# A change to a kernel

A Trainium2 kernel in Tile. Each change is traced through the code before it is run; then its result is given, and at the end why.

## The inputs

From the reference program:

~~~python
kernel_name = 'mk_recurrent_d1_jaxref_r2_63b9a3'
_drawn_inputs = setup_inputs
def setup_inputs(seed: int=0):
    np.random.seed(seed)
    _w = jnp.asarray
    def _L0_attn_setup():
        import jax, jax.numpy as jnp
        import numpy as np
        import math
        B, L, D, N = (8, 2048, 512, 16)
        key = jax.random.key(seed)
        k1, k2, k3, k4, k5, k6 = jax.random.split(key, 6)
        return {'x': jax.random.normal(k1, (B, L, D), dtype=jnp.float32), 'delta': jax.random.normal(k2, (D, N, 1), dtype=jnp.float32), 'alpha': jax.random.normal(k3, (D, N, 1), dtype=jnp.float32), 'beta': jax.random.normal(k4, (D, N, 1), dtype=jnp.float32), 'gamma': jax.random.normal(k5, (D, N), dtype=jnp.float32), 'omega': jax.random.normal(k6, (D,), dtype=jnp.float32)}
    _L0_attn_in = _L0_attn_setup()
    def _L0_ffn_setup():
        import jax, jax.numpy as jnp
        import numpy as np
        D_MODEL = 512
        NUM_EXPERTS = 8
        TOP_K = 2
        key = jax.random.key(seed)
        ks = jax.random.split(key, 5)
        scale = 1.0 / np.sqrt(D_MODEL)
        x = jax.random.normal(ks[0], (4, 1024, D_MODEL), dtype=jnp.float32)
        We = jax.random.uniform(ks[1], (NUM_EXPERTS, D_MODEL, D_MODEL), jnp.float32, -scale, scale)
        be = jax.random.uniform(ks[2], (NUM_EXPERTS, D_MODEL), jnp.float32, -scale, scale)
        Wg = jax.random.uniform(ks[3], (NUM_EXPERTS, D_MODEL), jnp.float32, -scale, scale)
        bg = jax.random.uniform(ks[4], (NUM_EXPERTS,), jnp.float32, -scale, scale)
        return {'x': x, 'We': We, 'be': be, 'Wg': Wg, 'bg': bg}
    _L0_ffn_in = _L0_ffn_setup()
    _d = {'L0_attn_x': _L0_attn_in['x'], 'L0_attn_delta': _L0_attn_in['delta'], 'L0_attn_alpha': _L0_attn_in['alpha'], 'L0_attn_beta': _L0_attn_in['beta'], 'L0_attn_gamma': _L0_attn_in['gamma'], 'L0_attn_omega': _L0_attn_in['omega'], 'L0_ffn_We': _L0_ffn_in['We'], 'L0_ffn_be': _L0_ffn_in['be'], 'L0_ffn_Wg': _L0_ffn_in['Wg'], 'L0_ffn_bg': _L0_ffn_in['bg']}
    _x0 = _d['L0_attn_x']
    _d['L0_attn_x'] = jax.random.normal(jax.random.fold_in(jax.random.key(seed), 1), (2, 4096, 512), dtype=_x0.dtype)
    del _x0
    return _d
def setup_inputs(seed=0):
    import zlib
    import numpy as np
    out = dict(_drawn_inputs(seed))
    spreads = {}
    factors = {'L0_ffn_be': 4.592}
    for name, (base, spread) in spreads.items():
        noise = np.random.default_rng([zlib.crc32(name.encode()), seed]).standard_normal(out[name].shape)
        drawn = base * np.exp(spread * noise) if base else spread * noise
        out[name] = jnp.asarray(drawn.astype(out[name].dtype))
    for name, factor in factors.items():
        out[name] = (out[name] * factor).astype(out[name].dtype)
    return out
~~~

## The kernel

This version passes the check below. Lines that stand in the diff are not repeated here, as marked.

~~~python
from contextlib import ExitStack
import concourse.bass as bass
import concourse.tile as tile
from concourse import mybir
from concourse.masks import make_identity
from concourse._compat import with_exitstack
FP = mybir.dt.float32
BF = mybir.dt.bfloat16
U32 = mybir.dt.uint32
I32 = mybir.dt.int32
AF = mybir.ActivationFunctionType
ALU = mybir.AluOpType
AX = mybir.AxisListType
# ... lines 14 to 21 stand in the diff
    tc: tile.TileContext,
    x: bass.AP,
    x_rev: bass.AP,
    params: bass.AP,
    omega: bass.AP,
    w_e: bass.AP,
    b_e: bass.AP,
    w_g: bass.AP,
    b_g: bass.AP,
    out: bass.AP,
    n_batch: int,
):
    nc = tc.nc
    C, _, D = x_rev.shape
    T = C * P
    NE = w_e.shape[0]
    KD = D // P
    N = params.shape[2] * P // D
    GD = P // N
    G = D // GD
    CB = C // n_batch
    NT = C + NE - 1
    QD = D // 4
    GQ = QD // GD
# ... lines 46 to 56 stand in the diff
    o_idx = [const.tile([P, NT], U32, name=f"o_idx{r}") for r in range(2)]
# ... lines 58 to 64 stand in the diff
        return ap.to_broadcast(list(shape))
    with ExitStack() as ab:
        abc = ab.enter_context(tc.tile_pool(name="ab_const", bufs=1))
        xn = big[:, 0:4, :].rearrange("p i (c d) -> p c i d", d=QD)
        xs = [big[:, i, :].rearrange("p (c d) -> p d c", d=QD) for i in range(4)]
        steps = abc.tile([P, P + 1], FP)
        carry = abc.tile([P, NP * n_batch, CB], FP)
        lnq = abc.tile([P, G], FP)
        q_chunk = abc.tile([P, G], FP)
        coef_p = abc.tile([P, G, NP], FP)
        stats = abc.tile([P, C, 4], FP)
# ... lines 76 to 82 stand in the diff
            steps, pattern=[[1, P + 1]], base=0, channel_multiplier=0,
            allow_small_or_imprecise_dtypes=True,
        )
        with ExitStack() as ph0:
            su = ph0.enter_context(tc.tile_pool(name="setup", bufs=1))
            xtp = ph0.enter_context(tc.tile_pool(name="xnT", bufs=2))
            ps_t = ph0.enter_context(tc.tile_pool(name="ps_t", bufs=3, space=PSUM))
            ps_k = ph0.enter_context(tc.tile_pool(name="ps_k", bufs=1, space=PSUM))
            ps_g = ph0.enter_context(tc.tile_pool(name="ps_g", bufs=2, space=PSUM))
            def late(i, n, m):
                return big[:, i, (C - n) * QD : (C - n) * QD + m]
            LC = 4
# ... lines 95 to 101 stand in the diff
            wg_sb = su.tile([P, KD, 32], FP)
            nc.gpsimd.memset(wg_sb, 0.0)
            nc.sync.dma_start(out=par, in_=params)
            nc.sync.dma_start(out=om, in_=omega)
            nc.sync.dma_start(out=wg_sb[:, :, 0:NE], in_=w_g)
            nc.sync.dma_start(out=gate_b, in_=b_g.to_broadcast([P, NE]))
            pa = su.tile([P, 2, G], FP)
            q = su.tile([P, G], FP)
            coef = su.tile([P, G], FP)
            nc.scalar.activation(pa, par[:, 0:2, :], AF.Sigmoid)
            nc.vector.tensor_mul(q, pa[:, 0, :], pa[:, 1, :])
            nc.vector.tensor_scalar(q, q, -1.0, 1.0, ALU.mult, ALU.add)
            nc.scalar.activation(lnq, q, AF.Ln)
            nc.vector.tensor_mul(coef, pa[:, 0, :], par[:, 2, :])
            nc.vector.scalar_tensor_tensor(
                coef, par[:, 3, :], float(N) ** -0.5, coef, ALU.mult, ALU.mult
            )
            own = su.tile([P, GD], FP)
            nc.gpsimd.memset(own, 1.0)
            nc.gpsimd.affine_select(
                out=own, in_=own, compare_op=ALU.is_ge, fill=0.0,
                base=0, pattern=[[-N, GD]], channel_multiplier=1,
            )
            nc.gpsimd.affine_select(
                out=own, in_=own, compare_op=ALU.is_ge, fill=0.0,
                base=N - 1, pattern=[[N, GD]], channel_multiplier=-1,
            )
            nc.gpsimd.memset(coef_w, 0.0)
            for a in range(NR):
                nc.gpsimd.tensor_tensor(
                    coef_w.rearrange("p (b a) j -> p a b j", a=NR)[:, a, :, a * GD : (a + 1) * GD],
                    bc(own.unsqueeze(1), P, G // NR, GD),
                    bc(coef.rearrange("p (b a) -> p a b", a=NR)[:, a, :].unsqueeze(2), P, G // NR, GD),
                    ALU.mult,
                )
            nc.gpsimd.memset(kp, 0.0)
            k_ps = ps_k.tile([P, KD, P], FP)
            for dt in range(KD):
                for h in range(2):
                    ex = ex_b[h].rearrange("p (j a t) -> p j a t", j=NR, a=2)
                    rates = lnq.rearrange("p (k j a) -> p k j a", k=KD, j=NR)[
                        :, dt, :, 2 * h : 2 * h + 2
                    ]
                    nc.gpsimd.tensor_tensor(
                        ex, bc(steps[:, 0:P].unsqueeze(1).unsqueeze(1), P, NR, 2, P),
                        bc(rates.unsqueeze(3), P, NR, 2, P), ALU.mult,
                    )
                    flat = ex.rearrange("p j a t -> p (j a t)")
                    nc.scalar.activation(flat, flat, AF.Exp)
                    for a in range(2):
                        for j in range(NR):
                            g = dt * 16 + j * 4 + 2 * h + a
                            nc.tensor.matmul(
                                k_ps[32 * j : 32 * j + 32, dt, :], coef_w[:, g, :], ex[:, j, a, :],
                                start=h == 0 and a == 0, stop=h == 1 and a == 1,
                            )
            nc.vector.tensor_copy(kp[:, :, P - 1 : 2 * P - 1], k_ps)
            nc.vector.tensor_add(kp[:, :, P - 1], kp[:, :, P - 1], om)
            nc.sync.dma_start(out=k_dram.rearrange("(dt p) m -> p dt m", p=P), in_=kp)
            nc.scalar.activation(q_chunk, lnq, AF.Exp, scale=float(P))
            own_p = su.tile([P, NP], FP)
            nc.gpsimd.tensor_add(own_p, own[:, 0:NP], own[:, NP : 2 * NP])
            for i in range(2, NR):
                nc.gpsimd.tensor_add(own_p, own_p, own[:, i * NP : (i + 1) * NP])
            nc.gpsimd.tensor_tensor(
                coef_p, bc(own_p.unsqueeze(1), P, G, NP), bc(coef.unsqueeze(2), P, G, NP), ALU.mult
            )
            nc.gpsimd.memset(carry, 1.0)
            nc.gpsimd.memset(carry[:, :, 0:1], 0.0)
            nc.gpsimd.memset(flip, 0.0)
            nc.gpsimd.affine_select(
                out=flip, in_=flip, compare_op=ALU.not_equal, fill=1.0,
                base=1 - P, pattern=[[1, P]], channel_multiplier=1,
# ... lines 175 to 182 stand in the diff
                    nc.vector.bn_stats(st[:, i, :], xt[:, i, :])
                    nc.vector.bn_aggr(stats[:, c + i, 2:4], st[:, i, :])
                rstd = stats[:, c : c + LC, 3]
                nc.scalar.activation(rstd, rstd, AF.Sqrt, bias=eps)
                nc.vector.reciprocal(rstd, rstd)
                xnT = xnT_b[c // LC % 2].rearrange("p (k c t) -> p k c t", k=KD, c=LC)
                for i in range(LC):
                    engine = nc.gpsimd if i == LC - 1 else nc.vector
                    engine.tensor_scalar(
                        xn[:, c + i, :, :], xt[:, i, :].rearrange("p (i d) -> p i d", d=QD),
                        stats[:, c + i, 2:3], stats[:, c + i, 3:4], ALU.subtract, ALU.mult,
                    )
                    pt = ps_t.tile([P, KD, P], FP, tag="pt")
                    for k in range(KD):
                        nc.tensor.transpose(pt[:, k, :], xn[:, c + i, k, :], ident)
                    nc.scalar.copy(xnT[:, :, i, :], pt)
                lq = ps_g.tile([P, P], FP, tag="lq")
                for k in range(KD):
                    for i in range(LC):
                        nc.tensor.matmul(
                            lq[32 * i : 32 * i + 32, :], wg_sb[:, k, :], xnT[:, k, i, :],
                            start=k == 0, stop=k == KD - 1,
                        )
                lqs = xtp.tile([P, P], FP, tag="lqs")
                nc.scalar.copy(lqs, lq)
                lt = ps_t.tile([P, LC, 32], FP, tag="pt")
                nc.tensor.transpose(lt.rearrange("p c j -> p (c j)"), lqs, ident)
                nc.vector.tensor_add(
# ... lines 211 to 226 stand in the diff
        )
        nc.gpsimd.iota(
# ... lines 229 to 237 stand in the diff
        nc.gpsimd.memset(mask[:, :, 0:1], 0.0)
        nc.gpsimd.memset(ones, 1.0)
        nc.gpsimd.memset(tri, 1.0)
        nc.gpsimd.affine_select(
            out=tri, in_=tri, compare_op=ALU.is_gt, fill=0.0,
            base=0, pattern=[[1, P]], channel_multiplier=-1,
        )
        ohs = [rtile("oh0", None, BF), rtile("oh1", None, BF)]
        tmp = rtile("tmp")
# ... lines 247 to 353 stand in the diff
        def load_toep(g):
# ... lines 355 to 394 stand in the diff
                    P, NS * NP, n_batch, CB - 1,
# ... lines 396 to 411 stand in the diff
            return pys
        def outputs(u, i, pys, toep):
            g = u * NS + i
            for r in range(NR):
                for d in range(NP):
# ... lines 417 to 423 stand in the diff
                        )
# ... lines 425 to 495 stand in the diff
            spare[region] = at + n * width
# ... lines 497 to 519 stand in the diff
            for before in puts:
                tc.declare_no_dep(
                    put.ins, before.ins, reason="each token has one slot: other rows"
                )
            puts.append(put)
        held_e = {}
        def experts_of(r, j, engine):
            n = 4
            key = (r, j // n, engine)
            if key not in held_e:
                j0 = j // n * n
                j1 = min(j0 + n, NT)
                _, held_e[key] = nc.values_load_multi_w_load_instructions(
                    e_idx[r][0:1, j0:j1], engines=[engine], min_val=0, max_val=NE - 1,
                    skip_runtime_bounds_check_because="a count of NE - 1 comparisons",
                )
            return held_e[key][j % n]
        work_list = [(r, j) for r in range(2) for j in range(NT)]
        def x_of(i):
            r, j = work_list[i]
            if r == 1 and j < FIRST:
                return x_b[j]
            return yx_b[i % len(yx_b)][:, D : 2 * D]
        def fetch(i):
            r, j = work_list[i]
            if r == 0 or j < FIRST:
                gather(x_of(i), x, x_idx[r][:, j : j + 1])
            if r == 1:
                gather(sg_b[j % len(sg_b)], s_dram[:, :], x_idx[r][:, j : j + 1])
# ... lines 549 to 632 stand in the diff
):
    import numpy as np
    import concourse.bacc as bacc
    from concourse.bass_utils import run_bass_kernel_spmd
    x = np.asarray(L0_attn_x)
    B, L, D = x.shape
    N = np.asarray(L0_attn_gamma).shape[-1]
    NE = np.asarray(L0_ffn_We).shape[0]
    C, KD = B * L // P, D // P
    def by_state(a):
        return np.asarray(a).reshape(D * N // P, P).T
    arrays = {
        "x": x.reshape(C * P, D),
        "x_rev": x.reshape(C, P, D)[:, ::-1, :],
        "params": np.stack(
            [by_state(a) for a in (L0_attn_delta, L0_attn_alpha, L0_attn_beta, L0_attn_gamma)],
            axis=1,
        ),
        "omega": np.asarray(L0_attn_omega).reshape(KD, P).T,
        "w_e": np.asarray(L0_ffn_We).transpose(0, 2, 1),
        "b_e": np.asarray(L0_ffn_be).reshape(1, NE, D),
        "w_g": np.asarray(L0_ffn_Wg).T.reshape(KD, P, NE).transpose(1, 0, 2),
        "b_g": np.asarray(L0_ffn_bg).reshape(1, NE),
    }
    arrays = {f"in_{k}": np.ascontiguousarray(a) for k, a in arrays.items()}
    nc = bacc.Bacc("TRN2", target_bir_lowering=False, num_devices=1)
    args = [
        nc.dram_tensor(k, a.shape, mybir.dt.from_np(a.dtype), kind="ExternalInput").ap()
        for k, a in arrays.items()
    ]
    args.append(nc.dram_tensor("out_0", (C * P, D), FP, kind="ExternalOutput").ap())
    with tile.TileContext(nc) as tc:
        tile_ssm_then_moe(tc, *args, n_batch=B)
    r = run_bass_kernel_spmd(nc, [arrays], core_ids=[0])
    return r.results[0]["out_0"].reshape(B, L, D)
~~~

## The check

Each version is built for the chip and then run in the instruction-level simulator with its race detector on. The run must end, and the outputs must be finite and agree with the reference within bounds. A version can fail by a data race, a semaphore race, a deadlock, NaN or inf, wrong values, a read of memory that it has not written, or a refusal by the build. The simulator fills memory that was never written with NaN and refuses most reads of bytes that still belong to an earlier tile. Tile gives a tile its slot at its first write; tiles of one tag take their slots in the order in which the code first writes them, while other ready work may be reordered; a deadlock over slots is found when the kernel is built. The race detector takes semaphore waits and drains, with what follows from them, as order. Queue order serves between TensorE's matmuls and transposes, except in the row-tile case below; on another engine it does not order a compute instruction's write after an earlier compute instruction's read, whatever the distance. It also counts as data races, when nothing orders them, two engines on one PSUM bank and 32-partition quadrant, reads included; two matmuls from different row tiles of one tiling mode into one bank and quadrant; and two Pool instructions in which different Q7 cores both read or both write the same 16 partitions, the cores being counted from each operand's start partition. A wait on an engine's compute instruction covers its earlier compute instructions. Most reads of SBUF or PSUM bytes last written under another tensor's name are refused, padding included.

## Change 1, to the kernel above

~~~diff
--- before.py
+++ after.py
@@ -14,8 +14,30 @@
 P = 128
 EPS = 1e-5
 SX = 4
-AHEAD = 5
+AHEAD = 6
 NOWHERE = float(1 << 20)
+class InOrder:
+    def __init__(self, tc):
+        self.tc = tc
+        self.last = {}
+        self.info = mybir.DependencyInfo(
+            mybir.DependencyClass.NoSync, mybir.DependencyReason.SCHED_ONLY
+        )
+        for name in ("tensor", "vector", "scalar", "gpsimd", "sync"):
+            setattr(self, name, InOrderEngine(self, getattr(tc.nc, name)))
+    def follow(self, made):
+        before = self.last.get(made.ins.engine)
+        if before is not None:
+            self.tc.add_manual_dep(made.ins, before.name, self.info, reason="in order")
+        self.last[made.ins.engine] = made.ins
+        return made
+class InOrderEngine:
+    def __init__(self, order, engine):
+        self.order = order
+        self.engine = engine
+    def __getattr__(self, name):
+        make = getattr(self.engine, name)
+        return lambda *args, **kwargs: self.order.follow(make(*args, **kwargs))
 @with_exitstack
 def tile_ssm_then_moe(
     ctx: ExitStack,
@@ -46,11 +68,13 @@
     NR = 4
     NP = GD // NR
     NS = 4
+    TB = 4
     PSUM = bass.MemoryType.PSUM
     const = ctx.enter_context(tc.tile_pool(name="const", bufs=1))
     dram = ctx.enter_context(tc.tile_pool(name="dram", bufs=1, space=bass.MemoryType.DRAM))
     k_dram = dram.tile([D, 2 * P], FP)
     s_dram = dram.tile([T, D + SX], FP)
+    slot_dram = [dram.tile([NT * P, 1], FP, name=f"slot{r}") for r in range(2)]
     yx_dram = dram.tile([T, 2 * D], FP)
     ident = const.tile([P, P], FP)
     x_idx = [const.tile([P, NT], U32, name=f"x_idx{r}") for r in range(2)]
@@ -58,7 +82,8 @@
     e_idx = [const.tile([P, NT], I32, name=f"e_idx{r}") for r in range(2)]
     make_identity(nc, ident)
     eps = const.tile([P, 1], FP)
-    sm = const.tile([P, 4, 12], FP)
+    io = InOrder(tc)
+    sm = const.tile([P, 6, 12], FP)
     nc.gpsimd.memset(eps, EPS)
     big = const.tile([P, 5, QD * C], FP)
     def bc(ap, *shape):
@@ -76,7 +101,7 @@
         gate_b = abc.tile([P, NE], FP)
         flip = abc.tile([P, P], FP)
         logits = abc.tile([P, C, NE], FP)
-        ldk = ab.enter_context(tc.tile_pool(name="toep", bufs=3))
+        ldk = ab.enter_context(tc.tile_pool(name="toep", bufs=TB))
         state = ab.enter_context(tc.tile_pool(name="state", bufs=1))
         work = ab.enter_context(tc.tile_pool(name="ab_work", bufs=2))
         nc.gpsimd.iota(
@@ -95,7 +120,7 @@
             xt_b = [big[:, 4, i * LC * D : (i + 1) * LC * D] for i in range(3)]
             ex_b = [big[:, 4, (3 * LC + 2 * i) * D : (3 * LC + 2 * i + 2) * D] for i in range(2)]
             coef_w = late(0, 16, G * 32).rearrange("p (g j) -> p g j", j=32)
-            xnT_b = [su.tile([P, KD * LC * P], FP, name="xnT"), late(2, 16, KD * LC * P)]
+            xnT_b = [late(2, 16, KD * LC * P), late(3, 16, KD * LC * P)]
             kp = late(1, 8, KD * 2 * P).rearrange("p (k m) -> p k m", k=KD)
             par = su.tile([P, 4, G], FP)
             om = su.tile([P, KD], FP)
@@ -175,8 +200,8 @@
             )
             for c in range(0, C, LC):
                 if c == C - 24:
-                    xnT_b[1] = big[:, 4, 3 * LC * D : 4 * LC * D]
-                xt = xt_b[c // LC % 3].rearrange("p (c d) -> p c d", d=D)
+                    xt_b, xnT_b = xt_b[0:2], [xt_b[2], big[:, 4, 3 * LC * D : 4 * LC * D]]
+                xt = xt_b[c // LC % len(xt_b)].rearrange("p (c d) -> p c d", d=D)
                 nc.sync.dma_start(out=xt, in_=x_rev[c : c + LC].rearrange("c p d -> p c d"))
                 st = xtp.tile([P, LC, 6], FP, tag="st")
                 for i in range(LC):
@@ -211,16 +236,14 @@
                     logits[:, c : c + LC, :], lt[:, :, 0:NE], bc(gate_b.unsqueeze(1), P, LC, NE)
                 )
         rt = ab.enter_context(tc.tile_pool(name="route", bufs=1))
-        rt2 = ab.enter_context(tc.tile_pool(name="route2", bufs=2))
         def rtile(name, shape=None, dt=FP):
             return rt.tile(shape or [P, C, NE], dt, name=name)
         iota_e = rtile("iota_e", [P, NE])
-        iota_s = rtile("iota_s", [P, P], BF)
         iota_f = rtile("iota_f", [P, P])
         mask = rtile("mask", [P, NE, C], BF)
         tri = rtile("tri", [P, P], BF)
         ones = rtile("ones", [P, P], BF)
-        back = rtile("back", [P, 1])
+        token = rtile("token", [P, C])
         nc.gpsimd.iota(
             iota_e, pattern=[[1, NE]], base=-NE, channel_multiplier=0,
             allow_small_or_imprecise_dtypes=True,
@@ -229,9 +252,8 @@
             iota_f, pattern=[[1, P]], base=0, channel_multiplier=0,
             allow_small_or_imprecise_dtypes=True,
         )
-        nc.gpsimd.tensor_copy(iota_s, iota_f)
         nc.gpsimd.iota(
-            back, pattern=[[1, 1]], base=P - 1, channel_multiplier=-1,
+            token, pattern=[[P, C]], base=P - 1, channel_multiplier=-1,
             allow_small_or_imprecise_dtypes=True,
         )
         nc.gpsimd.memset(mask, 1.0)
@@ -247,107 +269,100 @@
         tmp2 = logits
         tops = [rtile("top0", [P, C]), rtile("top1", [P, C])]
         first = rtile("first", [P, C])
-        lo = [rtile(f"lo{r}", [P, C]) for r in range(2)]
-        hi = [rtile(f"hi{r}", [P, C]) for r in range(2)]
-        i32 = rtile("i32", [P, 2, C], I32)
+        slots = [rtile(f"slots{r}", [P, C], U32) for r in range(2)]
         te = rtile("te", [P, 5, NE])
         te_i = rtile("te_i", [P, NE], I32)
-        ef = rtile("ef", [P, 2, NT])
-        ts = rtile("ts", [P, 2, NT])
+        ef = rtile("ef", [P, NT])
+        by_slot = rtile("by_slot", [P, P])
+        nc.gpsimd.memset(ef, NOWHERE)
+        for r in range(2):
+            nc.sync.dma_start(out=slot_dram[r].rearrange("(p j) o -> p (j o)", j=NT), in_=ef)
         def top2():
             for r in range(2):
                 top, oh = tops[r], ohs[r]
-                nc.vector.tensor_reduce(top, logits, AX.X, ALU.max)
-                nc.vector.tensor_tensor(
+                io.vector.tensor_reduce(top, logits, AX.X, ALU.max)
+                io.vector.tensor_tensor(
                     oh, logits, bc(top.unsqueeze(2), P, C, NE), ALU.is_equal
                 )
-                nc.vector.scalar_tensor_tensor(
+                io.vector.scalar_tensor_tensor(
                     tmp, oh, -float(NE), bc(iota_e.unsqueeze(1), P, C, NE), ALU.mult, ALU.add
                 )
-                nc.vector.tensor_reduce(first, tmp, AX.X, ALU.min)
-                nc.vector.tensor_scalar(first, first, float(NE), None, ALU.add)
-                nc.vector.tensor_tensor(
+                io.vector.tensor_reduce(first, tmp, AX.X, ALU.min)
+                io.vector.tensor_scalar(first, first, float(NE), None, ALU.add)
+                io.vector.tensor_tensor(
                     oh, bc(iota_e.unsqueeze(1), P, C, NE), bc(first.unsqueeze(2), P, C, NE),
                     ALU.is_equal,
                 )
                 if r == 0:
-                    nc.vector.scalar_tensor_tensor(
+                    io.vector.scalar_tensor_tensor(
                         logits, oh, -3.0e38, logits, ALU.mult, ALU.add
                     )
-            nc.vector.tensor_sub(first, tops[0], tops[1])
-            nc.scalar.activation(stats[:, :, 0], first, AF.Sigmoid)
-            nc.scalar.activation(stats[:, :, 1], first, AF.Sigmoid, scale=-1.0)
-        def positions(r, ps_r):
-            oh = ohs[r]
-            flat = oh.rearrange("p c e -> p (c e)")
-            pre = ps_r.tile([P, C, NE], FP, tag="rt", name=f"pre{r}")
-            tot = ps_r.tile([P, C, NE], FP, tag="tot", name=f"tot{r}")
-            nc.tensor.matmul(tot.rearrange("p c e -> p (c e)"), ones, flat, start=True, stop=True)
-            nc.tensor.matmul(pre.rearrange("p c e -> p (c e)"), tri, flat, start=True, stop=True)
-            by_e = tmp.rearrange("p c e -> p (c e)").rearrange("p (e c) -> p e c", e=NE)
-            upto = tmp2.rearrange("p c e -> p (c e)").rearrange("p (e c) -> p e c", e=NE)
-            nc.vector.tensor_copy(by_e, tot.rearrange("p c e -> p e c"))
-            nc.vector.tensor_tensor_scan(
+            io.vector.tensor_sub(first, tops[0], tops[1])
+            io.scalar.activation(stats[:, :, 0], first, AF.Sigmoid)
+            io.scalar.activation(stats[:, :, 1], first, AF.Sigmoid, scale=-1.0)
+        by_e = tmp.rearrange("p c e -> p (c e)").rearrange("p (e c) -> p e c", e=NE)
+        upto = tmp2.rearrange("p c e -> p (c e)").rearrange("p (e c) -> p e c", e=NE)
+        def count(r):
+            tot = ps_r.tile([P, C, NE], FP, tag="rt", name=f"tot{r}")
+            io.tensor.matmul(
+                tot.rearrange("p c e -> p (c e)"), ones, ohs[r].rearrange("p c e -> p (c e)"),
+                start=True, stop=True,
+            )
+            io.vector.tensor_copy(by_e, tot.rearrange("p c e -> p e c"))
+            io.vector.tensor_tensor_scan(
                 upto.rearrange("p e c -> p (e c)"), mask.rearrange("p e c -> p (e c)"),
                 by_e.rearrange("p e c -> p (e c)"), 0.0, ALU.mult, ALU.add,
             )
             n_t, ends, starts, one = (te[:, i, :] for i in range(4))
-            nc.vector.tensor_scalar(te_i, upto[:, :, C - 1], float(P - 1), None, ALU.add)
-            nc.vector.tensor_scalar(te_i, te_i, 7, None, ALU.arith_shift_right)
-            nc.vector.tensor_copy(n_t, te_i)
-            nc.vector.memset(one, 1.0)
-            nc.vector.tensor_tensor_scan(ends, one, n_t, 0.0, ALU.mult, ALU.add)
-            nc.vector.tensor_sub(starts, ends, n_t)
-            nc.vector.tensor_scalar(starts, starts, float(P), None, ALU.mult)
-            nc.vector.memset(ef[:, 0, :], 0.0)
+            io.vector.tensor_scalar(te_i, upto[:, :, C - 1], float(P - 1), None, ALU.add)
+            io.vector.tensor_scalar(te_i, te_i, 7, None, ALU.arith_shift_right)
+            io.vector.tensor_copy(n_t, te_i)
+            io.vector.memset(one, 1.0)
+            io.vector.tensor_tensor_scan(ends, one, n_t, 0.0, ALU.mult, ALU.add)
+            io.vector.tensor_sub(starts, ends, n_t)
+            io.vector.tensor_scalar(starts, starts, float(P), None, ALU.mult)
+            io.vector.memset(ef, 0.0)
             for e in range(NE - 1):
-                nc.vector.scalar_tensor_tensor(
-                    ef[:, 0, :], iota_f[:, 0:NT], ends[:, e : e + 1], ef[:, 0, :],
-                    ALU.is_ge, ALU.add,
-                )
-            nc.vector.tensor_copy(e_idx[r], ef[:, 0, :])
-            nc.vector.tensor_sub(upto, upto, by_e)
-            nc.vector.tensor_add(upto, upto, bc(starts.unsqueeze(2), P, NE, C))
-            nc.vector.tensor_add(tmp, pre, upto.rearrange("p e c -> p c e"))
-            nc.vector.tensor_mul(tmp, tmp, oh)
-            nc.vector.tensor_reduce(first, tmp, AX.X, ALU.add)
-            nc.vector.tensor_copy(i32[:, 0, :], first)
-            nc.vector.tensor_scalar(i32[:, 1, :], i32[:, 0, :], 127, None, ALU.bitwise_and)
-            nc.vector.tensor_copy(lo[r], i32[:, 1, :])
-            nc.vector.tensor_scalar(i32[:, 1, :], i32[:, 0, :], 7, None, ALU.arith_shift_right)
-            nc.vector.tensor_copy(hi[r], i32[:, 1, :])
-        def table_step(r, c, tab):
-            at = rt2.tile([P, P], BF, tag="at")
-            nc.vector.tensor_scalar(at, iota_s, lo[r][:, c : c + 1], None, ALU.is_equal)
-            val = rt2.tile([P, 2, NT], BF, tag="val")
-            vals = [float(c + 1), back]
-            for f in range(2):
-                nc.vector.tensor_scalar(
-                    val[:, f, :], iota_s[:, 0:NT], hi[r][:, c : c + 1], vals[f],
-                    ALU.is_equal, ALU.mult,
-                )
-            nc.tensor.matmul(
-                tab.rearrange("p f j -> p (f j)"), at,
-                val.rearrange("p f j -> p (f j)"), start=c == 0, stop=c == C - 1,
-            )
-        def table_end(r, tab):
-            nc.vector.tensor_copy(ts, tab)
-            row, none = ef[:, 0, :], ef[:, 1, :]
-            nc.vector.scalar_tensor_tensor(
-                row, ts[:, 0, :], float(P), ts[:, 1, :], ALU.mult, ALU.add
-            )
-            nc.vector.tensor_scalar(
-                x_idx[r], row, float(-P), 0.0, ALU.add, ALU.max
-            )
-            nc.vector.tensor_scalar(
-                none, ts[:, 0, :], 0.0, NOWHERE + P, ALU.is_equal, ALU.mult
-            )
-            nc.vector.scalar_tensor_tensor(
-                o_idx[r], row, float(-P), none, ALU.add, ALU.add
-            )
+                io.vector.scalar_tensor_tensor(
+                    ef, iota_f[:, 0:NT], ends[:, e : e + 1], ef, ALU.is_ge, ALU.add
+                )
+            io.vector.tensor_copy(e_idx[r], ef)
+            io.vector.tensor_sub(upto, upto, by_e)
+            io.vector.tensor_add(upto, upto, bc(starts.unsqueeze(2), P, NE, C))
+        def place(r):
+            pre = ps_r.tile([P, C, NE], FP, tag="rt", name=f"pre{r}")
+            io.tensor.matmul(
+                pre.rearrange("p c e -> p (c e)"), tri, ohs[r].rearrange("p c e -> p (c e)"),
+                start=True, stop=True,
+            )
+            io.vector.tensor_add(tmp, pre, upto.rearrange("p e c -> p c e"))
+            io.vector.tensor_mul(tmp, tmp, ohs[r])
+            io.vector.tensor_reduce(first, tmp, AX.X, ALU.add)
+            io.vector.tensor_copy(slots[r], first)
+        kept = {0: [], 1: []}
+        def tell(r, c):
+            put = io.gpsimd.indirect_dma_start(
+                out=slot_dram[r][:, :],
+                out_offset=bass.IndirectOffsetOnAxis(ap=slots[r][:, c : c + 1], axis=0),
+                in_=token[:, c : c + 1], in_offset=None, bounds_check=NT * P - 1, oob_is_err=False,
+            )
+            for before in kept[r]:
+                tc.declare_no_dep(put.ins, before.ins, reason="each token has its own slot")
+            kept[r].append(put)
+        def read_slots(r):
+            get = io.sync.dma_start(
+                out=by_slot[0:NT, :], in_=slot_dram[r].rearrange("(j p) o -> j (p o)", p=P)
+            )
+            data = mybir.DependencyInfo(mybir.DependencyClass.Sync, mybir.DependencyReason.DATA)
+            for put in kept[r]:
+                tc.add_manual_dep(get.ins, put.ins.name, data, reason="all slots are told")
+        def index(r):
+            ts = ps_r.tile([P, NT], FP, tag="rt", name=f"ts{r}")
+            io.tensor.transpose(ts, by_slot[0:NT, :], ident[0:NT, 0:NT])
+            io.vector.tensor_copy(o_idx[r], ts)
+            io.vector.tensor_scalar(x_idx[r], ts, float(T - 1), None, ALU.min)
         ps_w = ab.enter_context(tc.tile_pool(name="ps_w", bufs=1, space=PSUM))
-        ps_h = ab.enter_context(tc.tile_pool(name="ps_h", bufs=1, space=PSUM))
-        ps_y = ab.enter_context(tc.tile_pool(name="ps_y", bufs=NR, space=PSUM))
+        ps_y = ab.enter_context(tc.tile_pool(name="ps_y", bufs=NR + 2, space=PSUM))
         ps_r = ab.enter_context(tc.tile_pool(name="ps_r", bufs=1, space=PSUM))
         adds = state.tile([P, NS * NP, n_batch, CB], FP)
         nc.gpsimd.memset(adds[:, :, :, 0:1], 0.0)
@@ -355,40 +370,45 @@
             chans = slice(g * GD, (g + 1) * GD)
             toep = ldk.tile([P, GD, P], FP, tag="toep")
             src = k_dram[chans, 0:P]
-            nc.sync.dma_start(
+            io.sync.dma_start(
                 out=toep,
                 in_=bass.AP(src.tensor, src.offset, [[1, P], [2 * P, GD], [1, P]]),
             )
             return toep
-        def states(u):
+        def powers_of(u):
             gs = slice(u * NS, (u + 1) * NS)
             powers = work.tile([P, NS, P + 1], FP, tag="powers")
-            nc.gpsimd.tensor_tensor(
+            io.gpsimd.tensor_tensor(
                 powers, bc(steps.unsqueeze(1), P, NS, P + 1),
                 bc(lnq[:, gs].unsqueeze(2), P, NS, P + 1), ALU.mult,
             )
-            nc.scalar.activation(powers, powers, AF.Exp)
+            io.scalar.activation(powers, powers, AF.Exp)
             decay = work.tile([P, NS, NP * C], FP, tag="decay", bufs=1)
-            nc.gpsimd.tensor_tensor(
+            io.gpsimd.tensor_tensor(
                 decay, bc(carry.rearrange("p s c -> p (s c)").unsqueeze(1), P, NS, NP * C),
                 bc(q_chunk[:, gs].unsqueeze(2), P, NS, NP * C), ALU.mult,
             )
-            pw = ps_w.tile([P, NS, P], FP)
+            return powers, decay
+        def turn_powers(u, powers):
+            pw = ps_w.tile([P, NS, P], FP, tag="hw")
             for i in range(NS):
-                nc.tensor.transpose(pw[:, i, :], powers[:, i, 0:P], ident)
+                io.tensor.transpose(pw[:, i, :], powers[:, i, 0:P], ident)
             w = work.tile([P, NS, P], FP, tag="w", bufs=1)
-            nc.vector.tensor_copy(w, pw)
-            ph = ps_h.tile([P, NS, NP, C], FP)
+            io.vector.tensor_copy(w, pw)
+            return w
+        def states(u, w, decay):
+            gs = slice(u * NS, (u + 1) * NS)
+            ph = ps_w.tile([P, NS, NP, C], FP, tag="hw")
             for i in range(NS):
                 g = u * NS + i
                 for r in range(NR):
                     at = g % GQ * GD + r * NP
-                    nc.tensor.matmul(
+                    io.tensor.matmul(
                         ph[32 * r : 32 * r + 32, i, :, :], w[:, i, 32 * r : 32 * r + 32],
                         xs[g // GQ][:, at : at + NP, :], start=True, stop=True,
                     )
             by_seq = ph.rearrange("p i d (b c) -> p (i d) b c", b=n_batch)
-            nc.vector.tensor_mul(
+            io.vector.tensor_mul(
                 adds[:, :, :, 1:CB], by_seq[:, :, :, 0 : CB - 1],
                 bc(
                     coef_p[:, gs, :].rearrange("p g d -> p (g d)").unsqueeze(2).unsqueeze(3),
@@ -396,16 +416,16 @@
                 ),
             )
             s = work.tile([P, NS, NP, C], FP, tag="s")
-            nc.vector.tensor_tensor_scan(
+            io.vector.tensor_tensor_scan(
                 s.rearrange("p i d c -> p (i d c)"), decay.rearrange("p i c -> p (i c)"),
                 adds.rearrange("p d b c -> p (d b c)"), 0.0, ALU.mult, ALU.add,
             )
-            return powers, s
+            return s
         def outputs_begin(u, powers, s):
             pys = [ps_y.tile([P, NS, NP, C], FP, tag="py", name=f"py{r}") for r in range(NR)]
             for i in range(NS):
                 for r in range(NR):
-                    nc.tensor.matmul(
+                    io.tensor.matmul(
                         pys[r][:, i, :, :], powers[32 * r : 32 * r + 32, i, 1 : P + 1],
                         s[32 * r : 32 * r + 32, i, :, :], start=i == 0, stop=False,
                     )
@@ -417,7 +437,7 @@
                     ch = r * NP + d
                     for h in range(2):
                         half = slice(h * P // 2, (h + 1) * P // 2)
-                        nc.tensor.matmul(
+                        io.tensor.matmul(
                             pys[r][half, i, d, :], toep[:, ch, half],
                             xs[g // GQ][:, g % GQ * GD + ch, :],
                             start=False, stop=i == NS - 1 and d == NP - 1,
@@ -425,71 +445,89 @@
         def outputs_end(u, sq, pys):
             to = sq.rearrange("p c (s i r d) -> p s r i d c", i=NS, r=NR, d=NP)
             for r in range(NR):
-                nc.scalar.copy(to[:, u * NS % GQ // NS, r], pys[r])
+                copy = io.scalar.copy if r < NR - 1 else io.vector.tensor_copy
+                copy(to[:, u * NS % GQ // NS, r], pys[r])
         def keep_stats():
             ps = ps_r.tile([P, C, 4], FP, tag="rt", name="ps_stats")
-            nc.tensor.matmul(
+            io.tensor.matmul(
                 ps.rearrange("p c v -> p (c v)"), flip, stats.rearrange("p c v -> p (c v)"),
                 start=True, stop=True,
             )
             sf = tmp.rearrange("p c e -> p (c e)")[:, 0 : 4 * C].rearrange("p (c v) -> p c v", v=4)
-            nc.vector.tensor_copy(sf, ps)
-            nc.sync.dma_start(
+            io.vector.tensor_copy(sf, ps)
+            io.sync.dma_start(
                 out=s_dram[:, D : D + 4].rearrange("(c p) v -> p c v", p=P), in_=sf
             )
-        todo = []
-        tabs = {}
-        def open_table(r):
-            tabs[r] = ps_r.tile([P, 2, NT], FP, tag="tot", name=f"tab{r}")
-        todo.append([top2])
-        todo.append([lambda: positions(0, ps_r)])
-        todo.append([keep_stats])
-        todo.append([lambda: open_table(0)])
-        for c in range(0, C, 4):
-            todo.append([lambda c=c, i=i: table_step(0, c + i, tabs[0]) for i in range(4)])
-        todo.append([lambda: table_end(0, tabs[0])])
-        todo.append([lambda: positions(1, ps_r)])
-        todo.append([lambda: open_table(1)])
-        for c in range(0, C, 4):
-            todo.append([lambda c=c, i=i: table_step(1, c + i, tabs[1]) for i in range(4)])
-        todo.append([lambda: table_end(1, tabs[1])])
         w_all = big[:, 1:3, :].rearrange("p i (e k d) -> p (i e) k d", k=KD, d=D)
-        def load_experts(half):
-            for e in range(half * NE // 2, (half + 1) * NE // 2):
-                nc.sync.dma_start(out=w_all[:, e], in_=w_e[e].rearrange("(k p) h -> p k h", p=P))
-        held = states(0)
-        sq = None
+        def load_expert(e, half):
+            ks = slice(half * KD // 2, (half + 1) * KD // 2)
+            io.sync.dma_start(
+                out=w_all[:, e, ks], in_=w_e[e].rearrange("(k p) h -> p k h", p=P)[:, ks]
+            )
+        NC = 8
+        def store(qi, part):
+            cs = slice(part * C // NC, (part + 1) * C // NC)
+            io.sync.dma_start(
+                out=s_dram[:, D * qi // 4 : D * (qi + 1) // 4].rearrange(
+                    "(c p) d -> p c d", p=P
+                )[:, cs],
+                in_=sq_of(qi)[:, cs],
+            )
+        def sq_of(qi):
+            return big[:, (4, 0, 4, 0)[qi], :].rearrange("p (c d) -> p c d", d=QD)
+        between = {}
+        def at(n, f, *args):
+            between.setdefault(n, []).append((f, args))
+        at(0, top2)
+        for r in range(2):
+            at(3 + 4 * r, count, r)
+            at(5 + 4 * r, place, r)
+            for c in range(C):
+                at(6 + 22 * r + c // 3, tell, r, c)
+            at(31 + 22 * r, read_slots, r)
+            at(35 + 22 * r, index, r)
+        at(12, keep_stats)
+        for e in range(NE):
+            for half in range(2):
+                at(GQ * 2 + 1 + 4 * e + 2 * half, load_expert, e, half)
+        for qi in range(3):
+            for part in range(NC):
+                at(GQ * (qi + 1) + 2 + part, store, qi, part)
+        toeps = {g: load_toep(g) for g in range(TB - 1)}
+        powers, decay, s_in = {}, {}, {}
+        for u in range(2):
+            powers[u], decay[u] = powers_of(u)
+            s_in[u] = states(u, turn_powers(u, powers[u]), decay[u])
         for u in range(G // NS):
-            if u * NS % GQ == 0:
-                qi = u * NS // GQ
-                sq = big[:, (4, 0, 4, 0)[qi], :].rearrange("p (c d) -> p c d", d=QD)
-                if qi >= 2:
-                    load_experts(qi - 2)
-            ahead = states(u + 1) if (u + 1) * NS < G else None
-            pys = outputs_begin(u, *held)
+            pys = outputs_begin(u, powers.pop(u), s_in.pop(u))
+            ahead = u + 2 if (u + 2) * NS < G else None
             for i in range(NS):
-                toep = load_toep(u * NS + i)
-                if todo:
-                    for f in todo.pop(0):
-                        f()
-                outputs(u, i, pys, toep)
-            outputs_end(u, sq, pys)
-            held = ahead
-            if (u + 1) * NS % GQ == 0:
-                nc.sync.dma_start(
-                    out=s_dram[:, qi * QD : (qi + 1) * QD].rearrange("(c p) d -> p c d", p=P),
-                    in_=sq,
-                )
-        while todo:
-            for f in todo.pop(0):
-                f()
+                g = u * NS + i
+                if g + TB - 1 < G:
+                    toeps[g + TB - 1] = load_toep(g + TB - 1)
+                if ahead and i == 0:
+                    powers[ahead], decay[ahead] = powers_of(ahead)
+                if ahead and i == 2:
+                    w = turn_powers(ahead, powers[ahead])
+                outputs(u, i, pys, toeps.pop(g))
+                for f, args in between.pop(g, []):
+                    f(*args)
+            if ahead:
+                s_in[ahead] = states(ahead, w, decay[ahead])
+            outputs_end(u, sq_of(u * NS // GQ), pys)
+        assert not between, between
+        io.sync.dma_start(
+            out=big[:, 4, 0 : NE * D].rearrange("p (e d) -> p e d", d=D),
+            in_=b_e.to_broadcast([P, NE, D]),
+        )
+        for part in range(NC):
+            store(3, part)
     with ExitStack() as cc:
         mp = cc.enter_context(tc.tile_pool(name="more", bufs=1))
         ps_t = cc.enter_context(tc.tile_pool(name="ps_t2", bufs=2, space=PSUM))
         ps_e = cc.enter_context(tc.tile_pool(name="ps_e", bufs=4, space=PSUM))
         w_sb = big[:, 1:3, :].rearrange("p i (e k d) -> p (i e) k d", k=KD, d=D)
         be_sb = big[:, 4, 0 : NE * D].rearrange("p (e d) -> p e d", d=D)
-        nc.sync.dma_start(out=be_sb, in_=b_e.to_broadcast([P, NE, D]))
         spare = {4: NE * D, 3: 0, 0: 0}
         def buffers(n, region, width):
             at = spare[region]
@@ -497,23 +535,24 @@
             assert spare[region] <= QD * C
             return [big[:, region, at + i * width : at + (i + 1) * width] for i in range(n)]
         FIRST = AHEAD + 1
-        xn_b = buffers(2, 4, D) + buffers(1, 3, D)
-        xnT_b = buffers(2, 4, D) + buffers(1, 3, D)
-        yx_b = buffers(2, 4, 2 * D) + buffers(4, 3, 2 * D)
-        yx_b += [mp.tile([P, 2 * D], FP, name=f"yx{i}") for i in range(3)]
-        sg_b = buffers(5, 3, D + SX) + [mp.tile([P, D + SX], FP, name=f"sg{i}") for i in range(3)]
+        def more(n, width, name):
+            return [mp.tile([P, width], FP, name=f"{name}{i}") for i in range(n)]
+        xn_b = buffers(2, 4, D) + more(1, D, "xn")
+        xnT_b = buffers(2, 4, D) + more(2, D, "xnT")
+        yx_b = buffers(2, 4, 2 * D) + buffers(5, 3, 2 * D) + more(4, 2 * D, "yx")
+        sg_b = buffers(4, 3, D + SX) + more(6, D + SX, "sg")
         y_b = buffers(4, 0, D)
-        g_b = buffers(4, 0, D)
+        g_b = buffers(3, 0, D)
         o_b = buffers(4, 0, D)
-        x_b = buffers(4, 0, D) + [mp.tile([P, D], FP, name=f"x{i}") for i in range(FIRST - 4)]
+        x_b = buffers(5, 0, D) + more(FIRST - 5, D, "x")
         def gather(to, of, idx):
-            nc.gpsimd.indirect_dma_start(
+            io.gpsimd.indirect_dma_start(
                 out=to, out_offset=None, in_=of,
                 in_offset=bass.IndirectOffsetOnAxis(ap=idx, axis=0),
             )
         puts = []
         def scatter(to, r, j, of):
-            put = nc.gpsimd.indirect_dma_start(
+            put = io.gpsimd.indirect_dma_start(
                 out=to, out_offset=bass.IndirectOffsetOnAxis(ap=o_idx[r][:, j : j + 1], axis=0),
                 in_=of, in_offset=None, bounds_check=T - 1, oob_is_err=False,
             )
@@ -549,84 +588,114 @@
         def fetch_first(i):
             r, j = work_list[i]
             gather(yx_b[i % len(yx_b)], yx_dram[:, :], x_idx[r][:, j : j + 1])
+        def mean_of(i):
+            m = sm[:, i % 6, :]
+            io.vector.bn_stats(m[:, 0:6], x_of(i))
+            io.vector.bn_aggr(m[:, 6:8], m[:, 0:6])
+            io.scalar.activation(m[:, 8:9], m[:, 7:8], AF.Sqrt, bias=eps)
         def normalise(i):
             r, j = work_list[i]
             if r == 0:
-                m = sm[:, i % 4, :]
-                nc.vector.bn_stats(m[:, 0:6], x_of(i))
-                nc.vector.bn_aggr(m[:, 6:8], m[:, 0:6])
-                nc.scalar.activation(m[:, 8:9], m[:, 7:8], AF.Sqrt, bias=eps)
-                nc.vector.reciprocal(m[:, 8:9], m[:, 8:9])
+                m = sm[:, i % 6, :]
+                io.vector.reciprocal(m[:, 8:9], m[:, 8:9])
                 mean, rstd = m[:, 6:7], m[:, 8:9]
             else:
                 sg = sg_b[j % len(sg_b)]
                 mean, rstd = sg[:, D + 2 : D + 3], sg[:, D + 3 : D + 4]
-            nc.vector.tensor_scalar(
+            io.vector.tensor_scalar(
                 xn_b[i % len(xn_b)], x_of(i), mean, rstd, ALU.subtract, ALU.mult
             )
         def turn(i):
             xn = xn_b[i % len(xn_b)]
             pt = ps_t.tile([P, KD, P], FP)
             for k in range(KD):
-                nc.tensor.transpose(pt[:, k, :], xn[:, k * P : (k + 1) * P], ident)
-            nc.scalar.copy(xnT_b[i % len(xnT_b)], pt.rearrange("p k t -> p (k t)"))
+                io.tensor.transpose(pt[:, k, :], xn[:, k * P : (k + 1) * P], ident)
+            io.scalar.copy(xnT_b[i % len(xnT_b)], pt.rearrange("p k t -> p (k t)"))
         def expert(i):
             r, j = work_list[i]
             e = experts_of(r, j, mybir.EngineType.PE)
             xnT = xnT_b[i % len(xnT_b)]
             pe = ps_e.tile([P, D], FP, tag="pe")
             for k in range(KD):
-                nc.tensor.matmul(
+                io.tensor.matmul(
                     pe, xnT[:, k * P : (k + 1) * P],
                     w_sb[:, bass.ds(e, 1), k, :].rearrange("p e d -> p (e d)"),
                     start=k == 0, stop=k == KD - 1,
                 )
             return pe
-        def combine(i, pe):
+        def bias_of(i):
             r, j = work_list[i]
             e = experts_of(r, j, mybir.EngineType.DVE)
-            be = be_sb[:, bass.ds(e, 1), :].rearrange("p e d -> p (e d)")
+            return be_sb[:, bass.ds(e, 1), :].rearrange("p e d -> p (e d)")
+        def weights_of(i):
+            sg = sg_b[work_list[i][1] % len(sg_b)]
+            return sg[:, D : D + 1], sg[:, D + 1 : D + 2]
+        def end_first(i, pe):
+            r, j = work_list[i]
             yx = yx_b[i % len(yx_b)]
-            if r == 0:
-                nc.vector.tensor_add(yx[:, 0:D], pe, be)
-                scatter(yx_dram[:, :], r, j, yx)
-                return
-            sg = sg_b[j % len(sg_b)]
-            w1, w2 = sg[:, D : D + 1], sg[:, D + 1 : D + 2]
+            io.vector.tensor_add(yx[:, 0:D], pe, bias_of(i))
+            scatter(yx_dram[:, :], r, j, yx)
+        def take_first(i):
+            w1, w2 = weights_of(i)
+            io.scalar.activation(
+                y_b[i % len(y_b)], yx_b[i % len(yx_b)][:, 0:D], AF.Copy, scale=w1
+            )
+        def add_bias(i):
+            w1, w2 = weights_of(i)
             y = y_b[i % len(y_b)]
-            nc.scalar.activation(y, yx[:, 0:D], AF.Copy, scale=w1)
-            nc.vector.scalar_tensor_tensor(y, be, w2, y, ALU.mult, ALU.add)
-            nc.vector.scalar_tensor_tensor(y, pe, w2, y, ALU.mult, ALU.add)
-            nc.scalar.activation(g_b[i % len(g_b)], y, AF.Silu)
+            io.vector.scalar_tensor_tensor(y, bias_of(i), w2, y, ALU.mult, ALU.add)
+        def add_expert(i, pe):
+            w1, w2 = weights_of(i)
+            y = y_b[i % len(y_b)]
+            io.vector.scalar_tensor_tensor(y, pe, w2, y, ALU.mult, ALU.add)
+            io.scalar.activation(g_b[i % len(g_b)], y, AF.Silu)
         def put_out(i):
             r, j = work_list[i]
             g, o = g_b[i % len(g_b)], o_b[i % len(o_b)]
-            nc.vector.tensor_mul(g, g, sg_b[j % len(sg_b)][:, 0:D])
-            nc.vector.tensor_add(o, g, yx_b[i % len(yx_b)][:, D : 2 * D])
+            io.vector.tensor_mul(g, g, sg_b[j % len(sg_b)][:, 0:D])
+            io.vector.tensor_add(o, g, yx_b[i % len(yx_b)][:, D : 2 * D])
             scatter(out, r, j, o)
         n = len(work_list)
         for i in range(AHEAD):
             fetch(i)
-        for i in range(2):
+        for i in range(3):
+            mean_of(i)
             normalise(i)
-        turn(0)
-        for i, (r, j) in enumerate(work_list):
-            if i == NT:
-                for ii in range(NT, NT + AHEAD):
-                    fetch_first(ii)
+            if i < 2:
+                turn(i)
+        held = None
+        for i in range(n + 1):
+            r = work_list[i][0] if i < n else 1
+            ended = work_list[i - 1][0] if i else None
             if i + AHEAD < n:
                 fetch(i + AHEAD)
-                if i >= NT:
-                    fetch_first(i + AHEAD)
+            if i + 3 < NT:
+                mean_of(i + 3)
+            if ended == 0:
+                end_first(i - 1, held)
+            if i == NT:
+                for ii in range(NT, NT + AHEAD + 1):
+                    fetch_first(ii)
+            elif i > NT and i + AHEAD < n:
+                fetch_first(i + AHEAD)
+            if ended == 1:
+                add_expert(i - 1, held)
+            if i + 3 < n:
+                normalise(i + 3)
             if i + 2 < n:
-                normalise(i + 2)
-            if i + 1 < n:
-                turn(i + 1)
-            pe = expert(i)
-            combine(i, pe)
-            if i > NT:
+                turn(i + 2)
+            if i < n:
+                pe = expert(i)
+            if i >= NT:
+                if i == NT:
+                    take_first(i)
+                if i < n:
+                    add_bias(i)
+                if i + 1 < n:
+                    take_first(i + 1)
+            if ended == 1:
                 put_out(i - 1)
-        put_out(n - 1)
+            held = pe
 def kernel(
     L0_attn_x, L0_attn_delta, L0_attn_alpha, L0_attn_beta, L0_attn_gamma, L0_attn_omega,
     L0_ffn_We, L0_ffn_be, L0_ffn_Wg, L0_ffn_bg,
~~~

### Trace

1. Hunks, in order.
- `AHEAD` 5→6; `InOrder` adds NoSync edges per engine.
- `TB = 4` toep buffers; new `slot_dram[r]`, [NT·P, 1].
- `sm` 4→6 rows.
- `xnT_b` moves to `late(2,16)`, `late(3,16)`; at `c == C-24` two xt buffers, xnT in region 4.
- Routing: tables by matmul replaced by scatter `tell`, `read_slots`, `index`; `ef` prefilled with NOWHERE.
- PSUM: `ps_h` removed, `pw` and `ph` share tag "hw", `ps_y` gets 6 buffers, all of `ps_r` is tag "rt".
- `states` split, two trips ahead; one `pys` copy on VectorE.
- `between` schedule; stores in 8 parts; bias load moved.
- Expert phase: new buffer counts, deeper pipeline.

2. Constants: C=64, T=8192, KD=4, N=16, GD=8, G=64, NT=71, QD=128, GQ=16, NP=2, NS=4, 16 trips of u. A region of `big` holds 8192 floats.

3. Setup buffers. `late(i,16)` starts at 48·128=6144, length 2048: the bytes of chunks 48..63, written by `xn` only from c=48. The switch is at c=40. There `c//LC`=10, xt = `xt_b[0]`, then `xt_b[1]` at c=44; xnT alternates between 4096..6144 and 6144..8192 of region 4. No overlap with xt (0..4096). `kp` in `late(1,8)` and `coef_w` in region 0 are untouched. All are slices of one tile, written before read.

4. PSUM banks. "hw": `pw` 4·128 floats, `ph` 4·2·64=512 floats, one bank. `ps_y` 6 banks, "rt" [64,8]=512 floats, one bank. Total 8, which fits.

5. Slot deadlock under `InOrder`? Trip u+1 opens four `py` tiles: two free slots, two freed by the copies in `outputs_end(u)`, traced earlier. "hw": `pw` at i=2 needs the earlier `ph` released by `tensor_mul`, traced earlier; `ph` needs `w` copied, also earlier. "rt": each tile is read within its own function. "toep": load g+3 is the fourth live tile, with g-1 consumed earlier. Closed for these tags.

6. Tag "powers", pool `bufs=2`. The prologue writes powers[0], powers[1]. `outputs_begin(0)` reads powers[0]; at i=0 `powers_of(2)` takes that slot. `turn_powers(0)` read it earlier. On trip u, powers[u] is consumed before powers[u+2] is written, so two slots suffice. Tag "s": s[0], s[1] in the prologue; s[2] at the end of trip 0, after `outputs_begin(0)`. "decay" bufs=1: decay[0] is read by `states(0)` before `powers_of(1)`; decay[2] written at trip 0, read at its end, decay[3] on trip 1. The dict keeps references, but release follows the last accessor. "w" likewise. `ahead` is 2..15, never zero.

7. `between` indices. r=0: count 3, place 5, tell 6..27, read 31, index 35. r=1: count 7, place 9, tell 28..49, read 53, index 57. `load_expert`: 33+4e+2·half, last 63. Stores: 18..25, 34..41, 50..57. All ≤63, so the assert holds. `tmp`/`upto`: count(0) 3, place(0) 5, count(1) 7, place(1) 9, `keep_stats` 12: no interleaving. `ef` is memset in `count` after two tracked DMA reads. `by_slot` is rewritten at 53, after index(0) at 35.

8. Do expert loads overwrite live `xs`? `w_all`: experts 0..3 in region 1, 4..7 in region 2. Region 1 is read for g 16..31, and by `states` earlier; first load at 33. Region 2 is read for g 32..47; e=4 loads at 49. Both follow the last read.

9. `sq_of`. qi=0 goes to region 4, written at the end of u=0..3 (g≤15), stored 18..25. qi=1 goes to region 0, first written after g=19, with `xs[0]` last read at g=15; stored 34..41, after u=7 ends at 31. qi=2 writes region 4 from g=35, after the stores at ≤25; complete at 47, stored 50..57. qi=3 writes region 0 from the end of u=12 (g=51), after 41. The bias load into region 4 follows store(2) reads as a tracked write-after-read.

10. Slot tables. A slot is tile·128 + position; at most 64+7=71 tiles, so below NT·P. `token[p,c]` = 128c+127−p matches `x_rev`. The prefill covers all P·NT rows. `read_slots` reads [71,128], the transpose gives [128,71] fp32. Empty slots: `o_idx`=2^20, dropped by `bounds_check`; `x_idx`=min(…,8191), a valid row. fp32 into U32 outputs on VectorE existed for `x_idx` and converts exactly below 2^24.

11. Are the tells ordered against the prefill? Each `declare_no_dep` names only earlier puts. If the tracker holds only the latest writer, put 1 depends on put 0 alone and loses that edge; put 0 waits on the prefill, which `nc.sync` issues, and `InOrder` issues later puts after it on the same GpSimd queue, so the wait precedes them. The read gets an explicit Sync edge to each put ("all slots are told"). Argument order matches `follow`: the later instruction first. Rows differ per token, one element each.

12. Expert-phase region sums. Region 4: 4096+1024+1024+2048=8192. Region 3: 5·1024+4·516=7184. Region 0: (4+3+4+5)·512=8192. Asserts hold. SBUF: `big` 163,840 B; "more": xn 2048, xnT 4096, yx 16,384, sg 6·2080=12,480, x 2·2048=4096, sum 39,104; const about 2,600. Total about 205,550 against about 212,800.

13. toep 16,384 (+4,096); route loses `ts`, `i32`, `lo`, `hi`, `route2` (about 3.2 KB), gains slots, token, `by_slot` (about 1.3 KB). Bytes: 163,840; const 2,600; abc 516+1024+256+256+512+1024+32+512+2048≈6,200; toep 16,384; adds 2,048; work 4,160+2,048+2,048+4,096=12,352; route 32+512+1024+512+256+2048+2048+768+512+192+288+512≈8,700. Sum about 212,100, under about 212,800 by less than 1 KB, with padding estimated. During setup, toep reserves 4 KB more while `su` drops the 8 KB xnT. Tight, fitting.

14. Rings, r=0. `yx_b` has 11. `fetch(i+6)` writes slot (i+6)%11, last used by i−5, scattered at trip i−4. `sm` ring 6: `mean_of(i+3)` and `normalise(i+3)` in one trip. `xn` ring 3: normalise(i+3) overwrites i, turned at trip i−2. `xnT` ring 4: turn(i+2) overwrites i−2. `pe`: two live of four.

15. Crossing to r=1. fetch(71..76) at trips 65..70, fetch(77) at 71; j=0..6 < FIRST=7 use `x_b` (7 buffers). normalise(71..73) runs at 68..70 from `x_b` and `sg`, already fetched. Trip 71: `end_first(70)` scatters, then `fetch_first(71..77)` into slots 5..10 and 0; slot 4 holds item 70. normalise(78) at trip 75 reads yx fetched at 72. The gathers follow the last scatter in trace; whether they wait on all no-dep puts rests on the tracker, with the construct unchanged and puts on one queue whose full-tensor read is traced after all of them.

16. r=1 rings. `sg` ring 10: fetch(i+6) overwrites i−4, put out at i−3. `y` ring 4: i−1, i, i+1 live. `g` is written and read in one trip. At i=n: `add_expert(n−1)`, `put_out(n−1)`. `experts_of` loads through `nc` are tied by register use; the DVE call in `add_bias(i)` precedes use. Row 8191 of `yx_dram` and `s_dram` is written.

17. Weighing. No certain fault was found. The riskiest new access is the `slot_dram` scatter and read, closed by the `add_manual_dep` loop in `read_slots`; next come the sub-1 KB SBUF margin and the 64 Sync edges on one DMA, either of which could bring a build refusal. The forecast is a pass.

Verdict before the run: it passes the check (chance of passing: 62 in 100).

### Result

The version passed the check. It also gave the right result on a Trainium2 chip.

## Why change 1 passed

A near version failed with a data race:

~~~text
RaceCondition: Single-core race (core 0)
READ(slot0_62) without proper synchronization with prior op WRITE(slot0_62) that updates DMASW1_49 to 256, but this READ only waited on DMASW1_49 >= 240. Both are SDMA packets (numbered per (queue, engine) ring, over the whole run, in the order their producers registered them): prior is packet #121 on SWDGE queue 0 (qPoolDynamic) engine 0; current is packets on HWDGE queue of SP (qSPDynamicHW) engines 0 (#67 on engine 0): different DMA queues, and nothing but a waited semaphore orders packets across queues. Remedy: wait the earlier DMA's semaphore before issuing the later one.
[cut]
~~~

From that version to this one:

~~~diff
--- before.py
+++ after.py
@@ -351,7 +351,10 @@
             kept[r].append(put)
         def read_slots(r):
-            io.sync.dma_start(
+            get = io.sync.dma_start(
                 out=by_slot[0:NT, :], in_=slot_dram[r].rearrange("(j p) o -> j (p o)", p=P)
             )
+            data = mybir.DependencyInfo(mybir.DependencyClass.Sync, mybir.DependencyReason.DATA)
+            for put in kept[r]:
+                tc.add_manual_dep(get.ins, put.ins.name, data, reason="all slots are told")
         def index(r):
             ts = ps_r.tile([P, NT], FP, tag="rt", name=f"ts{r}")
~~~

The weakest place is the round trip through `slot_dram`. `tell` issues 64 scatters per round from GpSimd, with `declare_no_dep` between them, and `read_slots` then reads all rows from the SP queue.

The loop `tc.add_manual_dep(get.ins, put.ins.name, data, reason="all slots are told")` gives the read a Sync edge to every put. The `InOrder` edges are NoSync and per engine, so they cannot order these DMAs.

Without the loop, the message shows the read of `slot0_62` waiting on `DMASW1_49 >= 240`, while a prior write raises it to 256. That is one DMA's 16 short. The writer is on the SWDGE queue, so it is a `tell` put and not the prefill, the only other writer of that tile, which `nc.sync` issues. The message does not say which put.

The rule stands in the message and in the Trainium skill, "DMA: Bandwidth & Descriptors": a DMA that reads what another wrote must wait on that DMA's completion semaphore.

The message limits this to different queues. The skill adds that a shared queue does not order them either. The `yx_dram` scatters and gathers have the same no-dep shape without such a loop, but both run on GpSimd's queue. The printed lines do not show which waits order that pair. Reuse of `yx_b` alone does not: the first seven gathers take the slots of items 60 to 66, so it sets no wait on the scatters of items 67 to 70.

The trace in hindsight. Step 11 decided it, naming the Sync edge to each put; step 17 ranked that access riskiest.

Step 13 is false at "abc 516+1024+…": `carry` is 4·32 floats, 512 B, so that pool holds 5,668 B. The total is about 211,600 and the margin about 1.2 KB, not "less than 1 KB". Step 17's "sub-1 KB SBUF margin" inherits the error.

The build settles both open doubts: space suffices, and 64 Sync edges on one DMA are accepted.

Two steps rested on guesses about the tracker. Step 11 guessed at the prefill order. Step 15 leaned on "puts on one queue", which is no order by the skill's rule. The passing version keeps that construct, and its run showed no fault there.

To carry over. Where several scatter DMAs into one DRAM tile are freed from each other with `declare_no_dep` and a DMA on another queue then reads the tile, check that what the reader waits for covers every scatter, as a Sync edge to each does here. NoSync ordering edges do not supply that wait.
